# A change to a kernel

A Trainium2 kernel in raw Bass. Each change is traced through the code before it is run; then its result is given, and at the end why.

## The inputs

From the reference program:

~~~python
kernel_name = 'mk_vit_tower_d1_tok_img768_r4_cad461'
~~~

The reference program's inputs, by name, type and shape:

~~~text
x: float32 [64, 3, 96, 96]
L0_tok_ln1_g: float32 [768]
L0_tok_ln1_b: float32 [768]
L0_tok_W_lin: float32 [768, 192]
L0_tok_b_lin: float32 [192]
L0_tok_ln2_g: float32 [192]
L0_tok_ln2_b: float32 [192]
L0_tok_pos_embedding: float32 [1, 37, 192]
L0_tok_cls_token: float32 [1, 1, 192]
L0_attn_Wq: float32 [192, 512]
L0_attn_Wk: float32 [192, 512]
L0_attn_Wv: float32 [192, 768]
L0_attn_Wrk: float32 [32, 512]
L0_attn_r_w_bias: float32 [8, 64]
L0_attn_r_r_bias: float32 [8, 64]
L0_attn_Wo: float32 [768, 192]
L0_attn_bo: float32 [192]
L0_ffn_Wg: float32 [192, 8]
L0_ffn_W1: float32 [8, 192, 768]
L0_ffn_b1: float32 [8, 768]
L0_ffn_W2: float32 [8, 768, 192]
L0_ffn_b2: float32 [8, 192]
~~~

## The kernel

This version passes the check below. Parts that the changes do not touch are left out, as marked.

~~~python
from contextlib import ExitStack
import numpy as np
import concourse.bass as bass
from concourse import mybir
F32 = mybir.dt.float32
BF16 = mybir.dt.bfloat16
FP16 = mybir.dt.float16
F32R = mybir.dt.float32r
I32 = mybir.dt.int32
ALU = mybir.AluOpType
ACT = mybir.ActivationFunctionType
AX = mybir.AxisListType
B, C, IMG, PATCH = 64, 3, 96, 16
NH = IMG // PATCH
D = 192
T = NH * NH + 1
H, K, V, F = 8, 64, 96, 32
R = 2 * T - 1
E, HID = 8, 4 * D
CAP = int(1.25 * B * T * 2 / E)
EPS = 1e-5
IPG = 3
G = IPG * T
NG = -(-B // IPG)
STEPS = NG // 2
ROWS = NG * G
LAST = B * T - (NG - 1) * G
G2 = 2 * G
KD = D // 2
HB = H // 2
WIDE = 640
SKEW = WIDE - 1
REL_IMG = T * SKEW
SPLIT = 96
PD = C * PATCH * PATCH
PC = PD // 128
XF = NH * PD
TAIL = 4
XW = D + TAIL
NT = -(-CAP // 128)
HALF = CAP // 2
HC = HID // 128
FIRST_HALVES = ((0, 384), (384, CAP))
NQKV = 2 * H * K + H * V
HIGH_BY_DVE = (1, 3)
N_EARLY, N_CONST, N_QKV, N_AW = 5, 16, 12, 13
CHUNKS = NH
HALF_B = B // 2
QKV_PIECES = ((0, 512), (512, 1024), (1024, 1408), (1408, 1792))
GROUPS_A = 10
UNITS = NH * NH // 2
NF = NH // 2
# ... lines 53 to 59 stand in the diff
REPEATS_ACT = ((12, 16), (16, 20))
TILE_BANKS = (4, 5, 6, 2, 7, 0)
FAR = 1024.0
FOLD = 1221
BIG = 1.0e6
def level_step(n):
    return float(WAYS ** (LEVELS - 1 - n)) * 2.0 ** -24
assert NG % 2 == 0 and 36 * WIDE + H * R <= REL_IMG
BLOCKS = ((0, 0), (0, 1), (0, 2), (1, 0), (1, 1))
def head_at(j):
    return j % HB * 2 + j // HB
def is_step(s, n):
    return isinstance(s, int) and s == n
def tile_rows(i):
    return min(128, CAP - 128 * i)
def build(nc, x, ln1_g, ln1_b, W_lin, b_lin, ln2_g, ln2_b, pos_embedding, cls_token,
          Wq, Wk, Wv, Wrk, r_w_bias, r_r_bias, Wo, bo, Wg, W1, b1, W2, b2,
          c_ident, c_block, c_ind, c_pos, c_iota, c_upper, c_real, c_tok, c_blank, out):
    h_dram = nc.dram_tensor("h_tokens", [ROWS, D], F32).ap()
    rel_dram = nc.dram_tensor("rel_scores", [NG * IPG * REL_IMG + WIDE], F32).ap()
    xr_dram = nc.dram_tensor("routed_rows", [ROWS, XW], F32).ap()
    sums = nc.dram_tensor("running_sums", [B * T + NT * 128, D], F32).ap()
    with ExitStack() as ctx:
        def sb(name, shape, dt=F32):
            return ctx.enter_context(nc.sbuf_tensor(name, shape, dt))
        phase = ctx.enter_context(ExitStack())
        def early(name, shape, dt=F32):
            return phase.enter_context(nc.sbuf_tensor(name, shape, dt))
        def sem(name):
            return ctx.enter_context(nc.semaphore(name))
        PS = ctx.enter_context(nc.psum_tensor("PS", [128, 8, 512], F32))
        ident = sb("ident", [128, 128])
        eidx = sb("eidx", [128, E])
        h_all = sb("h_all", [G, NG + 2, D])
        b1s = sb("b1s", [128, 2, HC])
        b2e = sb("b2e", [128, 2, D])
        first = sb("first", [128, 2, NT])
        wsel = sb("wsel", [128, 2, NT])
        wtmp = sb("wtmp", [128, 2, NT])
        gid = sb("gid", [128, E, NT], I32)
        valid = sb("valid", [128, E, NT])
        wh = early("wh", [128, 3, NQKV], F32R)
        wl = early("wl", [128, 2, NQKV], F32R)
        wide = early("wide", [128, (NH // 2) * XF])
        block = early("block", [G, G])
        ind = early("ind", [G, IPG])
        pos_f = early("pos_f", [F, R])
        iota8 = early("iota8", [G, 2, E])
        upper = early("upper", [G, G])
        real = early("real", [G, NG])
        tok = early("tok", [G, NG])
        ones = early("ones", [128, 128])
        zeros = early("zeros", [128, D])
        meanw = early("meanw", [128, 128])
        g1 = early("g1", [128, PC])
        bb1 = early("bb1", [128, PC])
        blin = early("blin", [1, D])
        cB = early("cB", [128, D])
        g2B = early("g2B", [128, D])
        b2B = early("b2B", [128, D])
        xT = early("xT", [128, 3, G2], F32R)
        wrk = early("wrk", [F, H * K])
        rk = early("rk", [128, HB, R])
        rwb = early("rwb", [128, HB])
        rrb = early("rrb", [128, HB])
        wo = early("wo", [128, HC, D])
        boB = early("boB", [G, D])
        wg = early("wg", [KD, 2, E])
        def carve(memory):
            at = [0]
            def piece(parts, n, dt=F32):
                words = n if dt is F32 else n // 2
                a, at[0] = at[0], at[0] + words
                assert at[0] <= memory.shape[1]
                v = memory[0:parts, a:a + words]
                return v if dt is F32 else v.bitcast(dt)
            return piece
        xv = wide[:, :].rearrange("p (j w f) -> p j w f", j=NH // 2, w=NH)
        piece = carve(wide)
        wraw = piece(128, 3 * NQKV).rearrange("p (b n) -> p b n", b=3)
        piece = carve(wide)
# ... lines 141 to 150 left out
        piece = carve(wide)
# ... lines 152 to 155 left out
        piece = carve(wide)
# ... lines 157 to 161 left out
        pos = piece(G, NG * E).rearrange("p (a b) -> p a b", a=NG)
        ohp = piece(G, 2 * NG * E).rearrange("p (a b c) -> p a b c", a=2, b=NG)
        posk = piece(G, 2 * NG)
        above = piece(G, 2 * NG * (NT + 1)).rearrange("p (a b) -> p a b", a=2 * NG)
        ohq = piece(G, 2 * NG * NT).rearrange("p (a b) -> p a b", a=2 * NG)
        ohv = piece(G, 2 * NG * NT, FP16).rearrange("p (n j) -> p n j", n=NT)
        tiles = piece(G, 2 * NG)
        inrow = piece(G, 2 * NG, FP16)
        tfold = piece(128, E * NT)
        tneg = piece(128, E * NT)
        bn1 = early("bn1", [128, NH // 2, NH, 2, 6])
        mv1 = early("mv1", [128, NH // 2, NH, 2])
        ve1 = early("ve1", [128, NH // 2, NH])
        rs1 = early("rs1", [128, NH // 2, NH])
        bnt = early("bnt", [128, NH // 2, NH, 6])
        mvt = early("mvt", [128, NH // 2, NH, 2])
        vet = early("vet", [128, NH // 2, NH])
        rst = early("rst", [128, NH // 2, NH])
        nhalf = early("nhalf", [128, NH])
        xr_all = early("xr_all", [G, NG, XW])
        xn = early("xn", [G, 2, D])
        xn2 = early("xn2", [G, 2, D])
        xnT = early("xnT", [KD, 2, G2])
        st = early("st", [G, 6])
        mv = early("mv", [G, 2, 2])
        ve = early("ve", [G, 2])
        rs = early("rs", [G, 2])
        st2 = early("st2", [G, 6])
        mv2 = early("mv2", [G, 2, 2])
        ve2 = early("ve2", [G, 2])
        rs2 = early("rs2", [G, 2])
        mx = early("mx", [G, 2, H])
        rsum = early("rsum", [G, 2, H])
        rinv = early("rinv", [G, 2, H])
        logit = early("logit", [G, NG, E])
        m1 = early("m1", [G, NG])
        m2 = early("m2", [G, NG])
        i1 = early("i1", [G, NG])
        i2 = early("i2", [G, NG])
        oh = early("oh", [G, 2, NG, E])
        ohb = early("ohb", [G, NG, E])
        tmp8 = early("tmp8", [G, NG, E])
        l2 = early("l2", [G, NG, E])
        ex = early("ex", [G, NG])
        w01 = early("w01", [G, 2, NG])
        prio = early("prio", [G, NG])
        part_id = early("part_id", [128, 1], I32)
        part_bits = early("part_bits", [128, 2], I32)
        part_of = early("part_of", [128, 2])
        group_of = early("group_of", [128, E, WAYS])
        same_group = early("same_group", [128, E * WAYS])
        sums_to = early("sums_to", [128, LEVELS, 128], BF16)
        try_at = early("try_at", [128, LEVELS])
        thr = early("thr", [128, LEVELS])
        cnt = early("cnt", [128, LEVELS])
        cnt_bar = early("cnt_bar", [128, LEVELS])
        sgn_sum = early("sgn_sum", [128, LEVELS])
        enough = early("enough", [128, LEVELS], BF16)
        last_in = early("last_in", [128, 1])
        bars = early("bars", [G, NT + 1])
        tokc = early("tokc", [G, NG])
        tokp = early("tokp", [G, NG])
        slot_no = early("slot_no", [128, E, NT])
        upperb = early("upperb", [G, G], BF16)
        onesb = early("onesb", [G, G], BF16)
        narrow_stage = ExitStack()
        phase.enter_context(narrow_stage)
        narrow = narrow_stage.enter_context(nc.sbuf_tensor("narrow", [128, 60 * D], F32))
        piece = carve(narrow)
        W_raw = piece(128, PC * D).rearrange("p (c d) -> p c d", c=PC)
        W_cen = piece(128, PC * D).rearrange("p (c d) -> p c d", c=PC)
        posB = piece(128, NH * NF * D // 2).rearrange("p (c n) -> p c n", c=NH // 2)
        xTt = piece(128, 2 * 6 * 128).rearrange("p (a c n) -> p a c n", a=2, c=6)
        zt = piece(128, UNITS * D).rearrange("p (j w d) -> p j w d", j=NH // 2, w=NH)
        wsum = piece(128, D)
        wb1 = piece(128, D)
        clsB = piece(64, 2 * D).rearrange("p (a d) -> p a d", a=2)
        clsP = piece(64, D)
        piece = carve(narrow)
# ... lines 241 to 248 stand in the diff
        dest = piece(G, 2 * NG * E * NT, FP16).rearrange("p (e n j) -> p e n j", e=E, n=NT)
        narrow_stage.close()
        woh = early("woh", [128, HC, D], F32R)
        wol = early("wol", [128, HC, D], F32R)
        oTh = early("oTh", [128, 2, HC * G], F32R)
        oTl = early("oTl", [128, 2, HC * G], F32R)
        phase.close()
        w1r = sb("w1r", [128, 3, HID])
        w2r = sb("w2r", [128, HC, D])
        xe = sb("xe", [128, 2, NT, XW])
        w1h = sb("w1h", [128, 3, HID], F32R)
        w1l = sb("w1l", [128, 2, HID], F32R)
        w2hl = sb("w2hl", [128, HC, 2, D], F32R)
        b2w = sb("b2w", [128, NT, D])
        acc = sb("acc", [128, NT, D])
        xeT = sb("xeT", [128, 3, CAP], F32R)
        hTh = sb("hTh", [128, HC, CAP], F32R)
        hTl = sb("hTl", [128, HC, CAP], F32R)
        hf = sb("hf", [128, 2, CAP])
        ye = sb("ye", [128, 2, NT, D])
        s_const = sem("const_loaded")
        s_early = sem("tok_weights_loaded")
        s_x = [[sem(f"x_loaded{j}_{f}") for f in range(2)] for j in range(NH // 2)]
        s_aw = sem("attn_weights_loaded")
        s_set = sem("memsets_done")
        s_setv = sem("dve_consts_done")
        s_gw = sem("gw_done")
        s_mean = sem("colmean_psum")
        s_rkp = sem("rk_psum")
        s_wc = sem("w_centred")
        s_rk = sem("rk_ready")
        s_xrc = [sem(f"routed_rows_copied{g}") for g in range(2)]
        s_cls = sem("cls_ready")
        s_tT = sem("tok_transposed")
        s_tTa = sem("tok_evac_act")
        s_tz = sem("tok_product")
        s_tze = sem("tok_product_used")
        s_v1 = sem("tok_var1")
        s_r1 = sem("tok_rstd1")
        s_v2 = sem("tok_var2")
        s_r2 = sem("tok_rstd2")
        s_tn = sem("tok_normed")
        s_pos = sem("positions_ready")
        s_hb = sem("h_with_bias")
        s_wsel = sem("routing_weights_ready")
        s_ht = sem("tok_rows_ready")
        s_ht_last = sem("last_tok_rows_ready")
        s_brow = sem("bias_row_psum")
        s_cb = sem("bias_row_copied")
        s_ho = [sem(f"tok_rows_stored{j}") for j in range(2)]
        s_wo = sem("output_weights_loaded")
        s_h = sem("h_loaded")
        s_va = sem("ln1_var")
        s_ra = sem("ln1_rstd")
        s_xn = sem("ln1_rows")
        s_xTp = sem("xT_psum")
        s_xTh = sem("xT_high")
        s_xT = sem("xT_ready")
        s_qkv = sem("qkv_weights_loaded")
        s_wh = sem("qkv_weights_high")
        s_wl = sem("qkv_weights_low")
        s_qp = sem("q_psum")
        s_kp = sem("k_psum")
        s_qr = sem("q_for_relative_ready")
        s_q = sem("q_ready")
        s_k = sem("k_ready")
        s_rp = [sem(f"rel_psum{g}") for g in range(2)]
        s_re = [sem(f"rel_evacuated{g}") for g in range(2)]
        s_ro = [sem(f"rel_stored{g}") for g in range(2)]
        s_ri = [sem(f"rel_skewed{g}") for g in range(2)]
        s_vp = [sem(f"v_psum{g}") for g in range(2)]
        s_v = [sem(f"v_ready{g}") for g in range(2)]
        s_sp = [sem(f"scores_psum{g}") for g in range(2)]
        s_sc = [sem(f"scores_compact{g}") for g in range(2)]
        s_sh = [sem(f"scores_shifted{g}") for g in range(2)]
        s_p = [sem(f"probs_ready{g}") for g in range(2)]
        s_ptp = [sem(f"pT_psum{g}") for g in range(2)]
        s_pt = [sem(f"pT_ready{g}") for g in range(2)]
        s_op = [sem(f"o_psum{g}") for g in range(2)]
        s_o = [sem(f"o_ready{g}") for g in range(2)]
        s_otp = [sem(f"oT_psum{g}") for g in range(2)]
        s_oth = [sem(f"oT_high{g}") for g in range(2)]
        s_woh = sem("wo_high")
        s_wol = sem("wo_low")
        s_ot = [sem(f"oT_ready{g}") for g in range(2)]
        s_wop = [sem(f"proj_psum{g}") for g in range(2)]
        s_h1 = [sem(f"h1_ready{g}") for g in range(2)]
        s_vb = [sem(f"ln2_var{g}") for g in range(2)]
        s_rb = [sem(f"ln2_rstd{g}") for g in range(2)]
        s_xr = [sem(f"ln2_rows{g}") for g in range(2)]
        s_xrp = sem("xnT_psum")
        s_xrT = sem("xnT_ready")
        s_lp = sem("logits_psum")
        s_l = sem("logits_ready")
        s_d = sem("gap_ready")
        s_e = sem("gap_exp")
        s_iota = sem("iotas_ready")
        s_ktab = sem("search_tables_ready")
        s_mp = sem("member_prios_ready")
# ... lines 348 to 353 stand in the diff
        s_thr = sem("threshold_ready")
        s_ab = sem("kept_classes_ready")
        s_pre = sem("kept_before_psum")
        s_ohe = sem("choices_by_expert_ready")
        s_hot = sem("slot_one_hots_ready")
        s_tab = sem("slot_table_psum")
        s_gid = sem("slot_table_ready")
        s_xs = sem("routed_rows_stored")
        s_b2w = sem("output_bias_weighted")
        s_xe0 = sem("expert_rows_cleared")
        s_one = [sem(f"tile_gathered{n}") for n in range(NT)]
        s_ex = [sem(f"expert_rows_loaded{p}") for p in range(2)]
        s_eb = [sem(f"expert_biases_loaded{p}") for p in range(2)]
        s_w1r = sem("w1_loaded")
        s_w2r = sem("w2_loaded")
        s_w1h = sem("w1_high")
        s_w1l = sem("w1_low")
        s_w2h = sem("w2_high")
        s_w2l = sem("w2_low")
        s_xep = sem("xeT_psum")
        s_xeh = sem("xeT_high")
        s_xel = sem("xeT_low")
        s_hp = sem("hidden_psum")
        s_hg = sem("hidden_ready")
        s_hl = sem("hidden_low_ready")
        s_yp = sem("y_psum")
        s_ye = sem("y_scaled")
        s_zw = sem("w1_low_zeros")
        s_acc0 = sem("sums_cleared")
        s_ys = sem("y_scattered")
        s_h2 = sem("rows_with_attention_stored")
        s_out = sem("out_started")
        def bc(ap, shape):
            return ap.to_broadcast(shape)
        def heads(bank, n):
            return PS[0:G, bank:bank + 2, :].rearrange("p a (h t) -> p (a h) t", h=HB)[:, :, 0:n]
        def hidden_bank(c):
            return 2 + 2 * (c % 3)
        def both_banks(bank):
            return PS[:, bank:bank + 2, :].rearrange("p a n -> p (a n)")[:, 0:CAP]
        blk = ctx.enter_context(nc.Block())
        @blk.sync
        def _(sp):
            def patches(q):
                for u in range(2):
                    for h in range(2):
                        yield 32 * (2 * u + h), 2 * (q % (CHUNKS // 2)) + u, NF * h
            def load_x(q):
                images = slice(q // (CHUNKS // 2) * HALF_B, (q // (CHUNKS // 2) + 1) * HALF_B)
                for p0, n, w in patches(q):
                    sp.dma_start(wide[p0:p0 + HALF_B, q * (XF // 2):(q + 1) * (XF // 2)],
                                 x[n][images, w * PD:(w + NF) * PD]).then_inc(s_x[q // 2][q % 2], 16)
            sp.dma_start(W_raw[:, :, :], W_lin.rearrange("(c p) d -> p c d", p=128)).then_inc(s_early, 16)
            sp.dma_start(g1[:, :], ln1_g).then_inc(s_early, 16)
            sp.dma_start(bb1[:, :], ln1_b).then_inc(s_early, 16)
            row = lambda ap: ap.rearrange("(a d) -> a d", a=1)
            sp.dma_start(blin[:, :], row(b_lin)).then_inc(s_early, 16)
            sp.dma_start(ident[:, :], c_ident).then_inc(s_early, 16)
            load_x(0)
            load_x(1)
            load_x(2)
            sp.dma_start(g2B[:, :], bc(row(ln2_g), [128, D])).then_inc(s_const, 16)
            sp.dma_start(b2B[:, :], bc(row(ln2_b), [128, D])).then_inc(s_const, 16)
            for q in range(CHUNKS // 2):
                for p0, n, w in patches(q):
                    src = pos_embedding[0, 1 + n * NH + w:1 + n * NH + w + NF, :].rearrange("(a t) d -> a (t d)", a=1)
                    sp.dma_start(posB[p0:p0 + HALF_B, q, :], bc(src, [HALF_B, NF * D])).then_inc(s_const, 16)
            sp.dma_start(clsB[:, 0, :], bc(cls_token[0], [64, D])).then_inc(s_const, 16)
            sp.dma_start(clsB[:, 1, :], bc(pos_embedding[0, 0:1, :], [64, D])).then_inc(s_const, 16)
            sp.dma_start(block[:, :], c_block).then_inc(s_aw, 16)
            sp.dma_start(ind[:, :], c_ind).then_inc(s_aw, 16)
            sp.dma_start(pos_f[:, :], c_pos).then_inc(s_aw, 16)
            sp.dma_start(iota8[:, :, :], c_iota[0:G]).then_inc(s_aw, 16)
            sp.dma_start(eidx[:, :], c_iota[:, 0, :]).then_inc(s_aw, 16)
            sp.dma_start(upper[:, :], c_upper).then_inc(s_aw, 16)
            sp.dma_start(real[:, :], c_real).then_inc(s_aw, 16)
            sp.dma_start(wrk[:, :], Wrk).then_inc(s_aw, 16)
            sp.dma_start(rwb[:, :], r_w_bias).then_inc(s_aw, 16)
            sp.dma_start(rrb[:, :], r_r_bias).then_inc(s_aw, 16)
# ... lines 433 to 560 left out
        def _(pe):
# ... lines 562 to 810 left out
            def member_prios(a, z):
                for g in range(a, z):
                    pe.transpose(PS[:, TILE_BANKS[g // 4], (g % 4) * G:(g % 4 + 1) * G],
                                 mpb[:, g, :, :].rearrange("p e k -> p (e k)"), ident[0:G, 0:G]).then_inc(s_mpt, 1)
# ... lines 815 to 937 left out
        def _(act):
            def qkv_high(n):
                act.wait_ge(s_qkv, 16 * N_QKV)
                a, z = QKV_PIECES[n]
                nc.scalar.copy(wh[:, :, a:z], wraw[:, :, a:z]).then_inc(s_wh, 1)
            for u in range(UNITS):
# ... lines 944 to 946 left out
                nc.scalar.copy(xTt[:, u % 2, :, :].rearrange("p (a c) n -> p a (c n)", a=2),
# ... lines 948 to 951 left out
            def rows_transposed(s):
                act.wait_ge(s_xTp, s + 1)
                nc.scalar.copy(xT[:, 0:2, :].rearrange("p k n -> p (k n)"), PS[:, 2, 0:2 * G2]).then_inc(s_xTh, 1)
            def queries(s, q, bias, done):
                for m in range(HB):
                    if m % 2 == 0:
                        act.wait_ge(s_qp, s * 2 + m // 2 + 1)
                    last = nc.scalar.activation(q[:, m, :], PS[:, 1 - m // 2, (m % 2) * G2:(m % 2 + 1) * G2],
                                                ACT.Identity, bias=bias[:, m:m + 1], scale=K ** -0.5)
                last.then_inc(done, 1)
            def relative(s, g):
                act.wait_ge(s_rp[g], s + 1)
                if not is_step(s, 0):
                    act.wait_ge(s_ro[g], 96 * s)
                nc.scalar.copy(rel[:, g, :].rearrange("p (a n) -> p a n", a=2),
                               PS[0:G, (6, 0)[g]:(8, 2)[g], 0:HB * R]).then_inc(s_re[g], 1)
            def outputs(s, g):
                act.wait_ge(s_otp[g], s + 1)
                nc.scalar.copy(oTh[:, g, :].rearrange("p (a n) -> p a n", a=2),
                               PS[:, (6, 4)[g]:(8, 6)[g], 0:3 * G]).then_inc(s_oth[g], 1)
            def values(s, g):
                act.wait_ge(s_vp[g], s + 1)
                nc.scalar.copy(v_sb[:, g, :].rearrange("p (a n) -> p a n", a=2),
                               PS[0:G, 2 * g:2 * g + 2, 0:HB * V]).then_inc(s_v[g], 1)
            def probs(s, g):
                act.wait_ge(s_sh[g], s + 1)
                nc.scalar.activation(
                    pb[:, g, :].rearrange("p (h i t) -> p h i t", h=H, i=IPG),
                    bc(sc[:, g, :].rearrange("p (h a t) -> p h a t", h=H, a=1), [G, H, IPG, T]),
                    ACT.Exp).then_inc(s_p[g], 1)
            def gate_rows(s):
                act.wait_ge(s_xrp, s + 1)
                nc.scalar.copy(xnT[:, :, :].rearrange("p k n -> p (k n)"), PS[0:KD, 3, 0:2 * G2]).then_inc(s_xrT, 1)
            def logits(s):
                act.wait_ge(s_lp, s + 1)
                nc.scalar.copy(logit[:, bass.ds(2 * s, 2), :],
                               PS[0:G, 3, 0:2 * E].rearrange("p (g e) -> p g e", g=2)).then_inc(s_l, 1)
            def gap_exp(b_, at):
                act.wait_ge(s_d, b_ + 1)
                nc.scalar.activation(ex[:, at], ex[:, at], ACT.Exp).then_inc(s_e, 1)
            def last_step():
                s = STEPS - 1
                logits(s - 1)
                probs(s, 0)
                act.wait_ge(s_sh[1], s + 1)
                nc.scalar.activation(pb[0:T, 1, :].rearrange("p (h i t) -> p h i t", h=H, i=IPG)[:, :, 0, :],
                                     sc[0:T, 1, :].rearrange("p (h t) -> p h t", h=H), ACT.Exp).then_inc(s_p[1], 1)
                outputs(s, 0)
                act.wait_ge(s_otp[1], s + 1)
                nc.scalar.copy(oTh[:, 1, :].rearrange("p (a c n) -> p a c n", a=2, c=3)[:, :, :, 0:T],
                               PS[:, 4:6, 0:3 * G].rearrange("p a (c n) -> p a c n", c=3)[:, :, :, 0:T]
                               ).then_inc(s_oth[1], 1)
                gap_exp(0, slice(0, EARLY))
                gate_rows(s)
                logits(s)
                act.wait_ge(s_mp, 1)
                for a, z in REPEATS_ACT:
                    nc.scalar.copy(mpb[:, a:z], bc(mp[:, a:z, :].rearrange("p g (e a) -> p g e a", a=1),
                                                   [G, z - a, E, WAYS])).then_inc(s_mpr, 1)
                gap_exp(1, slice(EARLY, NG))
            rows_transposed(0)
            qkv_high(2)
            qkv_high(3)
            act.wait_ge(s_aw, 16 * N_AW)
            def step(s):
                before_ = not is_step(s, 0)
                if before_:
                    probs(s - 1, 0)
                if before_ and not is_step(s, 1):
                    logits(s - 2)
                queries(s, qr, rrb, s_qr)
                queries(s, qw, rwb, s_q)
                if before_:
                    probs(s - 1, 1)
                relative(s, 0)
                relative(s, 1)
                for g in range(2):
                    if before_:
                        outputs(s - 1, g)
                    values(s, g)
                rows_transposed(s + 1)
                if before_:
                    gate_rows(s - 1)
            step(0)
            act.wait_ge(s_wo, 16)
            nc.scalar.copy(woh[:, :, :], wo[:, :, :]).then_inc(s_woh, 1)
            step(1)
# ... lines 1039 to 1044 stand in the diff
                last = nc.scalar.copy(mp_act[:, (t - BY_DVE) * G:(t - BY_DVE + n) * G], PS[:, bank, 0:n * G])
            last.then_inc(s_mpr, 1)
            act.wait_ge(s_mpr, 3)
            for n in range(LEVELS):
                if n == 0:
# ... lines 1050 to 1056 stand in the diff
                    nc.scalar.copy(ohe[:, :, :, :], oh[:, :, :, :].rearrange("p k g e -> p e k g")).then_inc(s_ohe, 1)
            def w1_high(e):
                act.wait_ge(s_w1r, e * 64 + 64)
                if not is_step(e, 0):
                    act.wait_ge(s_hp, e * HC + HC)
                nc.scalar.copy(w1h[:, :, :], w1r[:, :, :]).then_inc(s_w1h, 1)
            def rows_high(e):
                act.wait_ge(s_xep, e + 2)
                for k in (1, 0):
                    nc.scalar.copy(xeT[:, k, :], both_banks(2 * k)).then_inc(s_xeh, 1)
            def w2_high(e, first):
                act.wait_ge(s_w2r, e * 16 + 16)
                if not first:
                    act.wait_ge(s_yp, e * NT)
                nc.scalar.copy(w2hl[:, :, 0, :], w2r[:, :, :]).then_inc(s_w2h, 1)
            def expert(e, p, i2):
                w2_high(e, False)
                act.wait_ge(s_eb[p], i2 * 32 + 32)
                for c in range(HC):
                    act.wait_ge(s_hp, e * HC + HC + c + 1)
                    src = PS[:, hidden_bank(c):hidden_bank(c) + 2, 0:HALF]
                    act.wait_ge(s_hl, e * HC + HC + c - 1)
                    last = nc.scalar.activation(hf[:, c % 2, :].rearrange("p (a n) -> p a n", a=2), src, ACT.Gelu,
                                                bias=b1s[:, p, c:c + 1])
                    if c not in HIGH_BY_DVE:
                        last = nc.scalar.activation(hTh[:, c, :].rearrange("p (a n) -> p a n", a=2), src, ACT.Gelu,
                                                    bias=b1s[:, p, c:c + 1])
                    last.then_inc(s_hg, 1)
                    if c == 1:
                        act.wait_ge(s_wsel, e + 1)
                        for n in range(NT):
                            last = nc.scalar.activation(b2w[:, n, :], b2e[:, p, :], ACT.Copy,
                                                        scale=wsel[:, p, n:n + 1])
                        last.then_inc(s_b2w, 1)
            def first_rows_high(half):
                a, z = FIRST_HALVES[half]
                act.wait_ge(s_xep, half + 1)
                for k in (1, 0):
                    nc.scalar.copy(xeT[:, k, a:z], PS[:, 2 * k + half, 0:z - a]).then_inc(s_xeh, 1)
            def first_expert():
                act.wait_ge(s_eb[0], 32)
                nc.scalar.activation(hf[:, 0, 0:1], b1s[:, 0, 0:1], ACT.Gelu)
                first_rows_high(0)
                for half, (a, z) in enumerate(FIRST_HALVES):
                    for c in range(HC):
                        act.wait_ge(s_hp, half * HC + c + 1)
                        src = PS[:, hidden_bank(c) + half, 0:z - a]
                        if c >= 2:
                            act.wait_ge(s_hl, half * HC + c - 1)
                        last = nc.scalar.activation(hf[:, c % 2, a:z], src, ACT.Gelu, bias=b1s[:, 0, c:c + 1])
                        if c not in HIGH_BY_DVE:
                            last = nc.scalar.activation(hTh[:, c, a:z], src, ACT.Gelu, bias=b1s[:, 0, c:c + 1])
                        last.then_inc(s_hg, 1)
                        if half == 0 and c == 3:
                            first_rows_high(1)
                        if half == 1 and c == 1:
                            act.wait_ge(s_wsel, 1)
                            for n in range(NT):
                                last = nc.scalar.activation(b2w[:, n, :], b2e[:, 0, :], ACT.Copy,
                                                            scale=wsel[:, 0, n:n + 1])
                            last.then_inc(s_b2w, 1)
            w1_high(0)
            w2_high(0, True)
            first_expert()
            rows_high(1)
            w1_high(1)
            with act.Fori(0, E // 2 - 1) as i:
                for p in (1, 0):
                    e = i * 2 + 2 - p
                    expert(e, p, i + 1 - p)
                    rows_high(e + 1)
                    w1_high(e + 1)
            expert(E - 1, 1, E // 2 - 1)
        @blk.vector
        def _(dve):
            v = nc.vector
            def ch(ins):
                dve.drain()
            v.memset(ones[:, :], 1.0)
# ... lines 1136 to 1155 left out
            v.tensor_copy(thr[:, 0:1], try_at[:, 0:1]).then_inc(s_ktab, 1)
# ... lines 1157 to 1357 left out
                outputs_low(s, 0)
                dve.wait_ge(s_oth[1], s + 1)
                part = lambda t: t[:, 1, :].rearrange("p (a c n) -> p a c n", a=2, c=3)[:, :, :, 0:T]
                v.tensor_tensor(part(oTl), PS[:, 4:6, 0:3 * G].rearrange("p a (c n) -> p a c n", c=3)[:, :, :, 0:T],
                                part(oTh).bitcast(F32), ALU.subtract).then_inc(s_ot[1], 1)
                choice_weights(0, before)
                residual(s)
                member_prios(before)
                dve.wait_ge(s_mp, 1)
                for a, z in REPEATS_DVE:
                    repeat_prios(a, z)
                dve.wait_ge(s_l, STEPS)
                first_choice(after)
                second_logit(after)
                choice_weights(1, after)
                member_prios(after)
                dve.wait_ge(s_mp, 4)
                repeat_prios(EARLY, NG)
            def qkv_low(n):
                dve.wait_ge(s_wh, n + 1)
                a, z = QKV_PIECES[n]
                v.tensor_tensor(wl[:, 0, a:z], wraw[:, 0, a:z], wh[:, 0, a:z].bitcast(F32), ALU.subtract)
                v.tensor_tensor(wl[64:128, 1, a:z], wraw[64:128, 2, a:z], wh[64:128, 2, a:z].bitcast(F32),
                                ALU.subtract).then_inc(s_wl, 1)
            for u in range(UNITS):
                j, w = u // NH, u % NH
                q = u // NF
                if u % NF == 0:
                    dve.wait_ge(s_r1, q + 1)
                dve.wait_ge(s_tz, u + 1)
                v.scalar_tensor_tensor(zt[:, j, w, :], PS[:, 4 + u % 4, 0:D], rs1[:, j, w:w + 1], cB[:, :],
                                       ALU.mult, ALU.add).then_inc(s_tze, 1)
                if q + 1 < CHUNKS:
                    if u % NF == 0:
                        ln1_stats(u + 3)
                        ln1_stats(u + 4)
                    if u % NF == 1:
                        ln1_stats(u + 4)
                        ln1_end(q + 1)
                if u % NF == 1 and q > 0:
                    ln2_rows((q - 1) // 2, (q - 1) % 2)
                if u % NF == 2 and u < UNITS - 1:
                    ln2_stats(q // 2, q % 2)
                if u == UNITS - 3:
                    dve.wait_ge(s_h, 32)
                    ln1_var(0)
                if u == UNITS - 2:
                    ln1_rows(0)
                    qkv_low(0)
            qkv_low(1)
            rows_low(0)
            dve.wait_ge(s_rkp, 1)
            v.tensor_copy(rk[:, :, :].rearrange("p m r -> p (m r)"), PS[:, 6, 0:HB * R]).then_inc(s_rk, 1)
            ln2_stats(NH // 2 - 1, 1)
            qkv_low(2)
            qkv_low(3)
            ln2_rows(NH // 2 - 1, 1)
            dve.wait_ge(s_pos, NH // 2)
            dve.wait_ge(s_tn, NH)
            z3 = zt[:, NH // 2 - 1, NF:]
            three = lambda b_: bc(b_[:, :].rearrange("p (a d) -> p a d", a=1), [128, NF, D])
            ch(v.tensor_tensor(z3, z3, three(g2B), ALU.mult))
            v.tensor_tensor(z3, z3, posB[:, NH // 2 - 1, :].rearrange("p (w d) -> p w d", w=NF),
                            ALU.add).then_inc(s_ht_last, 1)
            dve.wait_ge(s_aw, 16 * N_AW)
            dve.wait_ge(s_h, 64)
            step(0)
            dve.wait_ge(s_woh, 1)
            v.tensor_tensor(wol[:, :, :], wo[:, :, :], woh[:, :, :].bitcast(F32), ALU.subtract).then_inc(s_wol, 1)
            v.tensor_copy(upperb[:, :], upper[:, :])
            ch(v.tensor_scalar(tokp[:, :], tok[:, :], float(FOLD), None, ALU.is_ge))
            ch(v.scalar_tensor_tensor(tokc[:, :], tok[:, :], 2.0, tokp[:, :], ALU.mult, ALU.mult))
            ch(v.scalar_tensor_tensor(tokc[:, :], tokp[:, :], FOLD - 2.0, tokc[:, :], ALU.mult, ALU.subtract))
            ch(v.tensor_tensor(tokc[:, :], tokc[:, :], tok[:, :], ALU.add))
            ch(v.scalar_tensor_tensor(tokc[:, :], tokc[:, :], 1.0, real[:, :], ALU.add, ALU.mult))
            step(1)
            dve.wait_ge(s_h, 96)
            with dve.Fori(2, STEPS) as s:
                step(s)
# ... lines 1437 to 1449 stand in the diff
                dve.wait_ge(s_sgn, n + 1)
                v.tensor_tensor(enough[:, n:n + 1], sgn_sum[:, n:n + 1], cnt_bar[:, n:n + 1], ALU.is_le
                                ).then_inc(s_enough, 1)
            dve.wait_ge(s_ktab, 1)
            for n in range(LEVELS):
                search(n)
            dve.wait_ge(s_dig, LEVELS)
            v.tensor_scalar(last_in[:, :], PS[:, 3, 0:1], LEAST, None, ALU.add).then_inc(s_thr, 1)
            dve.wait_ge(s_dig, LEVELS + 1)
            t3 = bc(PS[0:G, 3:4, 128:256].rearrange("p a (e k) -> p a e k", k=WAYS)[:, :, :, 0], [G, NG, E])
            v.tensor_tensor(ab[:, :, 0, :], mp[:, :, :], t3, ALU.is_gt)
            v.tensor_tensor(ab[:, :, 1, :], mp[:, :, :], t3, ALU.is_equal).then_inc(s_ab, 1)
            dve.wait_ge(s_pre, 1)
            pre = PS[0:G, 7, 0:(NG + 1) * 2 * E].rearrange("p (g c e) -> p g c e", g=NG + 1, c=2)
            v.tensor_scalar(na[:, :], pre[:, NG, 0, :], -FAR, None, ALU.add)
            ch(v.scalar_tensor_tensor(posx[:, :, :], pre[:, 0:NG, 0, :], -FAR, ab[:, :, 0, :], ALU.add, ALU.mult))
            ch(v.tensor_tensor(posy[:, :, :], pre[:, 0:NG, 1, :],
                               bc(na[:, :].rearrange("p (a e) -> p a e", a=1), [G, NG, E]), ALU.add))
            ch(v.tensor_tensor(posy[:, :, :], posy[:, :, :], ab[:, :, 1, :], ALU.mult))
            ch(v.tensor_tensor(pos[:, :, :], posx[:, :, :], posy[:, :, :], ALU.add))
            ch(v.tensor_tensor(ohp[:, :, :, :], oh[:, :, :, :],
                               bc(pos[:, :, :].rearrange("p (a g) e -> p a g e", a=1), [G, 2, NG, E]), ALU.mult))
            ch(v.tensor_reduce(posk[:, :], ohp[:, :, :, :].rearrange("p k g e -> p (k g) e"), AX.X, ALU.add))
            ch(v.tensor_tensor(above[:, :, :], bc(posk[:, :].rearrange("p (j a) -> p j a", a=1), [G, 2 * NG, NT + 1]),
                               bc(bars[:, :].rearrange("p (a n) -> p a n", a=1), [G, 2 * NG, NT + 1]), ALU.is_ge))
            v.tensor_tensor(ohq[:, :, :], above[:, :, 0:NT], above[:, :, 1:NT + 1], ALU.subtract)
            ch(v.tensor_reduce(tiles[:, :], above[:, :, 1:NT], AX.X, ALU.add))
            v.scalar_tensor_tensor(inrow[:, :], tiles[:, :], -128.0, posk[:, :], ALU.mult, ALU.add)
            ch(v.tensor_tensor(ohv[:, :, :].rearrange("p n (k g) -> p k g n", k=2),
                               ohq[:, :, :].rearrange("p (k g) n -> p k g n", k=2),
                               bc(tokc[:, :].rearrange("p (a g b) -> p a g b", a=1, b=1), [G, 2, NG, NT]), ALU.mult))
            dve.wait_ge(s_ohe, 1)
            v.tensor_tensor(dest[:, :, :, :],
                            bc(ohe[:, :, :, :].rearrange("p e (a k) g -> p e a (k g)", a=1), [G, E, NT, 2 * NG]),
                            bc(ohv[:, :, :].rearrange("p (a n) j -> p a n j", a=1), [G, E, NT, 2 * NG]), ALU.mult
                            ).then_inc(s_hot, 1)
            dve.wait_ge(s_iota, 2)
            for k in range(2):
                at = slice(k * NG, (k + 1) * NG)
                v.tensor_tensor(onehot[:, :, at], row_no[:, :, at],
                                bc(inrow[:, at].rearrange("p (a j) -> p a j", a=1), [G, 128, NG]), ALU.is_equal
                                ).then_inc(s_hot, 1)
            dve.wait_ge(s_tab, 1)
            tab = PS[:, 0, 0:E * NT]
            ch(v.tensor_scalar(tneg[:, :], tab, -1.0, 0.0, ALU.mult, ALU.max))
            v.tensor_scalar(tfold[:, :], tab, 0.0, float(FOLD), ALU.is_lt, ALU.mult)
            v.scalar_tensor_tensor(tvoid[:, :], tab, 0.0, slot_no[:, :, :].rearrange("p e n -> p (e n)"),
                                   ALU.is_equal, ALU.mult)
            v.tensor_scalar(valid[:, :, :].rearrange("p e n -> p (e n)"), tab, 0.0, None, ALU.not_equal)
            ch(v.scalar_tensor_tensor(tid[:, :], tneg[:, :], 2.0, tab, ALU.mult, ALU.add))
            ch(v.scalar_tensor_tensor(tvoid[:, :], tfold[:, :], -1.0, tvoid[:, :], ALU.add, ALU.add))
            v.tensor_tensor(gid[:, :, :].rearrange("p e n -> p (e n)"), tid[:, :], tvoid[:, :], ALU.add
                            ).then_inc(s_gid, 1)
            def w1_low(e):
                dve.wait_ge(s_w1h, e + 1)
                v.tensor_tensor(w1l[:, 0, :], w1r[:, 0, :], w1h[:, 0, :].bitcast(F32), ALU.subtract)
                v.tensor_tensor(w1l[64:128, 1, :], w1r[64:128, 2, :], w1h[64:128, 2, :].bitcast(F32),
                                ALU.subtract).then_inc(s_w1l, 1)
            def rows_low(e, p):
                dve.wait_ge(s_xeh, e * 2 + 3)
                ch(v.tensor_tensor(xeT[:, 2, :], both_banks(2), xeT[:, 1, :].bitcast(F32), ALU.subtract))
                dve.wait_ge(s_xeh, e * 2 + 4)
                v.tensor_tensor(xeT[0:64, 1, :], both_banks(0)[0:64], xeT[0:64, 0, :].bitcast(F32),
                                ALU.subtract).then_inc(s_xel, 1)
            def routing(e, p, i):
                t = lambda n: xe[:, p, :, D + n]
                ch(v.tensor_scalar(first[:, p, :], t(2), eidx[:, bass.ds(e, 1)], None, ALU.is_equal))
                ch(v.tensor_tensor(wtmp[:, p, :], first[:, p, :], t(0), ALU.mult))
                ch(v.tensor_scalar(first[:, p, :], first[:, p, :], -1.0, 1.0, ALU.mult, ALU.add))
                ch(v.tensor_tensor(wsel[:, p, :], first[:, p, :], t(1), ALU.mult))
                ch(v.tensor_tensor(wsel[:, p, :], wsel[:, p, :], wtmp[:, p, :], ALU.add))
                v.tensor_tensor(wsel[:, p, :], wsel[:, p, :],
                                valid[:, bass.ds(e, 1), :].rearrange("p a n -> p (a n)"), ALU.mult).then_inc(s_wsel, 1)
            def hidden_low(e, p):
                dve.wait_ge(s_w2h, e + 1)
                v.tensor_tensor(w2hl[:, :, 1, :], w2r[:, :, :], w2hl[:, :, 0, :].bitcast(F32), ALU.subtract
                                ).then_inc(s_w2l, 1)
                for c in range(HC):
                    dve.wait_ge(s_hg, e * HC + HC + c + 1)
# ... lines 1529 to 1593 left out
        def _(pool):
# ... lines 1595 to 1626 left out
            def bias(s):
# ... lines 1628 to 1662 left out
            bias(0)
            ln1(1)
            bias(1)
            with pool.Fori(1, STEPS) as s:
                ln1(s + 1)
                bias(s + 1)
# ... lines 1669 to 1773 left out
~~~

## The check

Each version is built for the chip and then run in the instruction-level simulator with its race detector on. The run must end, and the outputs must be finite and agree with the reference within bounds. A version can fail by a data race, a semaphore race, a deadlock, NaN or inf, wrong values, a read of memory that it has not written, or a refusal by the build. The simulator fills memory that was never written with NaN and refuses most reads of bytes that still belong to an earlier tile.

## Change 1, to the kernel above

~~~diff
--- before.py
+++ after.py
@@ -53,7 +53,7 @@
 WAYS, LEVELS = 16, 6
 LEAST = -0.25 - 2.0 ** -24
 HALF_ULP = 2.0 ** -25
-BY_DVE = 12
+BY_DVE = 9
 BY_ACT = NG - BY_DVE
 EARLY = NG - 2
 REPEATS_DVE = ((0, 6), (6, 12))
@@ -241,8 +241,8 @@
         onehot = piece(G, 2 * NG * 128, FP16).rearrange("p (n j) -> p n j", n=128)
         row_no = piece(G, 2 * NG * 128, FP16).rearrange("p (n j) -> p n j", n=128)
         ohe = piece(G, 2 * NG * E, FP16).rearrange("p (e k g) -> p e k g", e=E, k=2)
-        junk_v = piece(128, BY_DVE * G, BF16)
-        junk_a = piece(128, BY_ACT * G, BF16)
+        junk_v = piece(128, BY_DVE * G + 1, BF16)
+        junk_a = piece(128, BY_ACT * G + 1, BF16)
         mp_act = piece(128, BY_ACT * G)
         tid = piece(128, E * NT)
         tvoid = piece(128, E * NT)
@@ -348,6 +348,7 @@
         s_mpr = sem("member_prios_repeated")
         s_tail = sem("row_tails_ready")
         s_mpt = sem("member_prios_psum")
+        s_fourth = sem("fourth_tiles_copied")
         s_sgn = sem("signs_summed")
         s_enough = sem("enough_ready")
         s_dig = sem("digit_psum")
@@ -1039,6 +1040,9 @@
             with act.Fori(2, STEPS) as s:
                 step(s)
             last_step()
+            act.wait_ge(s_mpt, 12)
+            nc.scalar.copy(mp_act[:, 0:3 * G].rearrange("p (a n) -> p a n", a=3),
+                           PS[:, TILE_BANKS[0]:TILE_BANKS[0] + 3, 3 * G:4 * G]).then_inc(s_fourth, 1)
             for n, bank in ((4, TILE_BANKS[3]), (4, TILE_BANKS[4]), (2, TILE_BANKS[5])):
                 t = 4 * TILE_BANKS.index(bank)
                 act.wait_ge(s_mpt, t + n)
@@ -1050,7 +1054,7 @@
                     act.wait_ge(s_ktab, 1)
                 else:
                     act.wait_ge(s_thr, n)
-                nc.scalar.activation(junk_a[:, :], mp_act[:, :], ACT.Sign, bias=thr[:, n:n + 1], scale=-1.0,
+                nc.scalar.activation(junk_a[:, 0:BY_ACT * G], mp_act[:, :], ACT.Sign, bias=thr[:, n:n + 1], scale=-1.0,
                                      accum_out=sgn_sum[:, n:n + 1]).then_inc(s_sgn, 1)
                 if n == 0:
                     act.wait_ge(s_mp, 4)
@@ -1437,13 +1441,13 @@
             last_step()
             def search(n):
                 if n == 0:
-                    dve.wait_ge(s_mpt, BY_DVE)
+                    dve.wait_ge(s_fourth, 1)
                 else:
                     dve.wait_ge(s_dig, n)
                     v.tensor_tensor(thr[:, n:n + 1], PS[:, 3, 0:1], try_at[:, n:n + 1], ALU.add).then_inc(s_thr, 1)
                     dve.wait_ge(s_thr, n)
-                ch(v.tensor_scalar(junk_v[:, :].rearrange("p (a n) -> p a n", a=BY_DVE // 4),
-                                   PS[:, TILE_BANKS[0]:TILE_BANKS[0] + BY_DVE // 4, 0:4 * G], thr[:, n:n + 1], None, ALU.is_gt, ALU.add,
+                ch(v.tensor_scalar(junk_v[:, 0:BY_DVE * G].rearrange("p (a n) -> p a n", a=3),
+                                   PS[:, TILE_BANKS[0]:TILE_BANKS[0] + 3, 0:3 * G], thr[:, n:n + 1], None, ALU.is_gt, ALU.add,
                                    accum_out=cnt[:, n:n + 1]))
                 ch(v.tensor_scalar(cnt_bar[:, n:n + 1], cnt[:, n:n + 1], 2.0, float(BY_ACT * G - 2 * CAP),
                                    ALU.mult, ALU.add))
~~~

### Trace

1. The hunks in order.
 - `BY_DVE = 9`; `BY_ACT = NG - BY_DVE` follows.
 - `junk_v` and `junk_a` gain one bf16 element each. `mp_act` is resized through BY_ACT, so `tid`, `tvoid` and `dest` move.
 - New semaphore `s_fourth`.
 - ACT gains a wait `s_mpt >= 12` and a copy from PSUM banks 4, 5, 6, columns 3G:4G, into `mp_act[:, 0:3G]`, with `s_fourth += 1`.
 - ACT's Sign writes a slice of `junk_a`.
 - DVE's `search(0)` waits on `s_fourth` instead of `s_mpt`, and every search reads columns 0:3G of banks 4 to 6.

2. Constants. T = 37, G = 111, NG = ceil(64/3) = 22, CAP = int(740.0) = 740, NT = 6, STEPS = 11. BY_ACT goes from 10 to 13. BY_DVE*G = 999 and BY_ACT*G = 1443, both odd.
 Does `carve` lose half a word? `words = n if dt is F32 else n // 2`: 1000//2 = 500 and 1444//2 = 722, so the bitcast views have 1000 and 1444 elements and the slices of 999 and 1443 fit. The added +1 is what closes this.

3. Does the second carve of `narrow` still fit in 60*192 = 11520 words? onehot 2816, row_no 2816 (5632), ohe 176 (5808), junk_v 500 (6308), junk_a 722 (7030), mp_act 1443 (8473), tid 48, tvoid 48 (8569), dest 2*22*8*6/2 = 1056 (9625). It fits, and `narrow` itself does not grow.

4. Which older bytes do the moved pieces cover? In the first carve W_raw ends at 1152, W_cen 2304, posB 4032, xTt 5568, zt 9024, wsum 9216, wb1 9408, clsB 9792, clsP 9984.
 `mp_act` moves from 7029..8139 to 7030..8473. It now reaches the z3 rows of `zt` (15*192 + 5568 = 8448). Those rows are stored to DRAM and come back under `s_h`; `dve.wait_ge(s_h, 96)` stands before DVE's Fori. The ACT write comes after `s_mpt >= 12`, which follows PE transposes of `mpb`, which follow DVE's `member_prios`, after that wait. The stores' own code is left out, but reloading rows not yet stored would already break the h data.
 `dest` now extends from 9291 to 9625 and covers part of `clsB`. DVE writes it after the whole attention phase, behind the same `s_h` chain that carries the class rows. The tensors opened after `narrow_stage.close()` (woh, wol, oTh, oTl: 1152+1152+1332+1332 = 4968 words) end below 5808, so no moved piece meets them. The late tensors after `phase.close()` total about 29140 words from the start of the phase; wh, wl and wide alone take 22784 there and the further early tensors carry the start of `narrow` to roughly 35000, so these do not meet it either.

5. Is every tile counted exactly once? PE puts tile g at `PS[:, TILE_BANKS[g // 4], (g % 4) * G:...]`. Banks 4, 5, 6 hold tiles 0-3, 4-7, 8-11. DVE reads 0:333 in each: tiles 0,1,2,4,5,6,8,9,10, nine in all. ACT's new copy reads 333:444: tiles 3, 7, 11, into slots 0, 1, 2.
 The following loop uses t = 12, 16, 20 with n = 4, 4, 2: slots 3..7, 7..11, 11..13. All 13 slots of `mp_act` are written, with no gap and no overlap; the Sign over 1443 elements reads no unwritten word.

6. Does the threshold arithmetic agree? The number above thr in ACT's part is (N - sgn_sum)/2 with N = 1443. The test cnt + (N - sgn)/2 >= CAP becomes sgn <= 2*cnt + N - 2*CAP. `cnt_bar` is `cnt * 2.0 + float(BY_ACT * G - 2 * CAP)` = 2*cnt - 37, which moves with BY_ACT, and `enough` is `ALU.is_le`. N being odd only changes parity, because each element still gives +1 or -1 (a tie is handled by the offset of try_at, whose lines are not printed; the split does not affect which values can tie). Integers of this size are exact in fp32.

7. Are the transposes visible to DVE now that its own `s_mpt` wait is gone? Chain: PE's 12th transpose raises `s_mpt` to 12; `act.wait_ge(s_mpt, 12)`; copy; `.then_inc(s_fourth, 1)`; `dve.wait_ge(s_fourth, 1)`. The PE call order is left out, but the earlier wait for 12 covered exactly tiles 0-11. For n >= 1 no new PE write to banks 4 to 6 is implied: digits go to bank 3. Ordered by transitivity.

8. Bank conflicts: the Trainium skill's PSUM page says two engines on one bank and quadrant collide even at disjoint columns and even for two reads. ACT's read of 333:444 and DVE's read of 0:333 share banks 4, 5, 6. ACT's increment sits on the copy itself, and DVE starts only after it, so they do not overlap. PE meanwhile writes tiles 12 and up into banks 2, 7, 0. Could DVE still touch 4 to 6 from the last step when ACT copies? `outputs_low`, the `part(oTl)` subtraction and `residual(s)` all precede `member_prios(before)` on DVE, and `dve.wait_ge(s_mp, 1)` waits on its result, before any repeat that feeds a transpose. No overlap. ACT's later copies use banks 2, 7, 0, while `search(0)` uses 4 to 6.

9. Is the new copy finished before Sign reads `mp_act`? `act.wait_ge(s_mpr, 3)` waits on `last.then_inc(s_mpr, 1)`: ACT's two repeats plus this one give 3. If the left-out `repeat_prios` also raised `s_mpr`, that wait would be loose already for the three old copies. DVE's `s_mp` counts (1, two repeats, 1 = 4) suggest its increments go to `s_mp`. The new copy precedes the last copy on ACT, whose queue is strict FIFO per the Trainium skill's PSUM page, and the old first two copies carry no increment of their own. The new one stands in the same place.

10. Deadlock. ACT reaches the new wait after `gap_exp(1, ...)`, which needs `s_d` = 2 from DVE's `second_logit(after)`. DVE does that before `search(0)`, as it does `repeat_prios(EARLY, NG)`. PE's first twelve transposes need repeats 0..12 from DVE, done before its `s_l` wait. Nothing DVE must supply lies behind `s_fourth`. `s_fourth` has one increment and one wait, outside loops, so no stray increment can meet it. The semaphores number about 150, of the 256 on the core, of which some are reserved.

11. Operand legality. The ACT input is PS[:, 4:7, 333:444], fp32, byte offset 1332, a multiple of 4; three dims, several banks, as in `PS[:, 4:6, ...]`. Its output is fp32 in SBUF. DVE's input [128, 3, 333] has the same rank as before, and the bf16 output rows of 333 go to SBUF, where the start needs only 2-byte alignment. `accum_out` stays one fp32 column.

12. Later reuse of banks 4 to 6 by hidden matmuls comes long after the search, whose digits depend on both ACT's `s_sgn` and DVE's `s_enough`, so the new ACT read is behind them.

13. Weighing. No fault is found. The riskiest new access is ACT's read of banks 4 to 6 beside DVE's read of the same banks; `dve.wait_ge(s_fourth, 1)` closes it. Remaining doubt lies in left-out lines that might use BY_DVE or BY_ACT, and in `s_mpr`. The forecast is a pass.

Verdict before the run: it passes the check (chance of passing: 90 in 100).

### Result

The version passed the check. It also gave the right result on a Trainium2 chip.

## Why change 1 passed

A near version failed with a data race:

~~~text
PsumBankConflict: PSUM bank conflict (core 0): DVE READ(PS) and the earlier Activation READ(PS) both use PSUM bank 4, partitions 0-31, and nothing orders them: the earlier instruction is Activation instruction #238 and engine DVE is only synchronized with Activation instructions through #237.
Prior Instruction I-2561 : ACT TensorCopy wait:S[member_prios_psum]>=12 out=[dt.float32@narrow_set+7030:[[11520, 128], [1, 333]]] in=[dt.float32@PS_set+2381:[[4096, 128], [512, 3], [1, 111]]] 
[cut]
~~~

From that version to this one:

~~~diff
--- before.py
+++ after.py
@@ -349,4 +349,5 @@
         s_tail = sem("row_tails_ready")
         s_mpt = sem("member_prios_psum")
+        s_fourth = sem("fourth_tiles_copied")
         s_sgn = sem("signs_summed")
         s_enough = sem("enough_ready")
@@ -1042,5 +1043,5 @@
             act.wait_ge(s_mpt, 12)
             nc.scalar.copy(mp_act[:, 0:3 * G].rearrange("p (a n) -> p a n", a=3),
-                           PS[:, TILE_BANKS[0]:TILE_BANKS[0] + 3, 3 * G:4 * G])
+                           PS[:, TILE_BANKS[0]:TILE_BANKS[0] + 3, 3 * G:4 * G]).then_inc(s_fourth, 1)
             for n, bank in ((4, TILE_BANKS[3]), (4, TILE_BANKS[4]), (2, TILE_BANKS[5])):
                 t = 4 * TILE_BANKS.index(bank)
@@ -1441,5 +1442,5 @@
             def search(n):
                 if n == 0:
-                    dve.wait_ge(s_mpt, 12)
+                    dve.wait_ge(s_fourth, 1)
                 else:
                     dve.wait_ge(s_dig, n)
~~~

The split makes two engines read the same PSUM banks. ACT's new copy takes `3 * G:4 * G` (columns 333 to 443) of banks 4 to 6, and DVE's search takes `0:3 * G` of those banks.

The rule comes from the Trainium skill's PSUM page, and the message enforces it: two engines must not use one bank and quadrant at once, reads against reads and disjoint columns included.

In the near version both engines waited for `s_mpt` to reach 12, so PE released both and nothing ordered one after the other. Its message names the ACT TensorCopy with `wait:S[member_prios_psum]>=12` and input `PS_set+2381`, which is 4*512+333, against a DVE READ of bank 4. It says DVE was synchronized with Activation only through #237, while the copy was #238.

Here the copy carries `.then_inc(s_fourth, 1)`, and DVE begins with `dve.wait_ge(s_fourth, 1)`. The increment fires when the copy completes. Because ACT waited for `s_mpt` 12 first, the same wait also orders PE's twelve transposes before DVE.

The passing kernel before the change had ACT copying only banks 2, 7 and 0 at that point. The counts still agree: nine tiles for DVE, thirteen for ACT.

The trace in hindsight. The forecast was right. Step 8 decided it, with step 7 showing that PE's transposes still reach DVE through ACT. Recounting: 9625 words in `narrow`, `mp_act` at 7030 (the message prints the same offset), 13 filled slots, and 2*cnt - 37 all hold.

Steps 4, 7, 9 and 10 rested partly on left-out lines: the store and reload behind `s_h`, PE's call order and the body of `repeat_prios`. Step 9's `s_mp` tally was a guess. The pass settles the doubts about BY_DVE, BY_ACT and `s_mpr` for the simulator's check; the chip run shows a right result there.

To carry over. When a change splits a PSUM bank's columns between two engines, even for reads only, check that a completion increment from one engine gates the other. A shared wait on the producer does not order the two readers.
